# Decoder layer: selective state scan, cross-attention and a feed-forward stage

A Trainium2 kernel in raw Bass, and a series of changes to it. Each change is traced through the code, then its result is given.

The K and V projections run in groups of four heads: the scalar engine copies each weight and context tile to a high part, another engine subtracts to get the low part, and the tensor engine adds three products per chunk in the `acc` banks. The scalar engine copies the sums to `kst` and `vst`, and the sync queue stores them to DRAM scratch. Beside this, a normalised x is transposed through the `misc` banks into `y`, projected to the scan's parameters, turned into `dt_` by a softplus, and scanned on the vector engine three states at a time while gpsimd adds the products into `y`. A software pipeline of 64 steps then handles attention, two per head, and a feed-forward stage closes the layer. Each engine has its own instruction stream, and counting semaphores order every exchange between them.

## The inputs

The reference program's inputs, by name, type and shape:

~~~text
x: float32 [8, 128, 512]
ctx_4096: float32 [8, 128, 512]
mask_BxSxS2_bk0: bool [8, 128, 128]
L0_attn_A_log: float32 [512, 16]
L0_attn_D: float32 [512]
L0_attn_x_proj_w: float32 [48, 512]
L0_attn_dt_proj_w: float32 [512, 16]
L0_attn_dt_proj_b: float32 [512]
L0_xattn_position_bias: float32 [32, 128, 128]
L0_xattn_ln_weight: float32 [512]
L0_xattn_w_q: float32 [4096, 512]
L0_xattn_w_k: float32 [4096, 512]
L0_xattn_w_v: float32 [4096, 512]
L0_xattn_w_out: float32 [512, 4096]
L0_ffn_W: float32 [512, 512]
L0_ffn_b: float32 [512]
L0_ffn_A: float32 [16, 16, 512]
L0_ffn_B: float32 [16, 512, 16]
L0_ffn_probs: float32 [16]
~~~

## The kernel

This version passes the check below. Parts that the changes do not touch are left out, as marked.

~~~python
from contextlib import ExitStack
import concourse.bass as bass
from concourse import mybir
F32 = mybir.dt.float32
F32R = mybir.dt.float32r
BF16 = mybir.dt.bfloat16
U8 = mybir.dt.uint8
ALU = mybir.AluOpType
ACT = mybir.ActivationFunctionType
AX_X = mybir.AxisListType.X
P = 128
B = 8
S = 128
D = 512
C = D // P
T = B * S
H = 32
N = 16
R = 16
RX = R + 2 * N
G = 4
NG = H // G
HB = B // 2
HT = HB * S
KP = 2 * G
V_LN2 = 4
K_LN2 = 2
WARM = 24
KZ = 5
STEPS = 2 * H
TRI = 3
SCANS = N // TRI
REST = N - TRI * SCANS
J = TRI * C
E = 16
ER = E * 16 // P
EPS = 1e-5
MASKED = -1e30
def decoder_layer(nc, a):
    k_dram = nc.dram_tensor("k_scratch", (STEPS, P, HT), F32, kind="Internal").ap()
    v_dram = nc.dram_tensor("v_scratch", (STEPS, P, HT), F32, kind="Internal").ap()
    xp_dram = nc.dram_tensor("xp_scratch", (2, N, T), F32, kind="Internal").ap()
    v_dram_g = v_dram.rearrange("(q h) p x -> q p h x", h=G)
    with ExitStack() as whole:
        def sb(stack, name, shape, dt=F32, side="left"):
            return stack.enter_context(nc.sbuf_tensor(name, shape, dt, side=side))
        acc = whole.enter_context(nc.psum_tensor("acc", [P, 4, 512], F32))
        misc = whole.enter_context(nc.psum_tensor("misc", [P, 4, 512], F32))
# ... lines 49 to 112 left out
        ot_hi = [sb(whole, f"ot_hi{i}", [P, HT], F32R) for i in pair]
        ot_lo = [sb(whole, f"ot_lo{i}", [P, HT], F32R) for i in pair]
        w_tok = w[:, :, :].rearrange("p c (h d) -> p (c h) d", d=D)
        xp_sb = base[:, 0:2, :].rearrange("p h t -> p (h t)")
        ctx_raw = base[:, :, :].rearrange("p (c h) t -> p c (h t)", c=C)
        def sem(name):
            return whole.enter_context(nc.semaphore(name))
        x_in = [sem(f"x_in{i}") for i in range(2)]
        ctx_in = [sem(f"ctx_in{i}") for i in range(C)]
        params_in, x_again, wraw_in = sem("params_in"), sem("x_again"), sem("wraw_in")
        k_stored = [sem(f"k_stored{i}") for i in range(2)]
        v_stored = [sem(f"v_stored{i}") for i in range(2)]
        xp_stored = sem("xp_stored")
        bc_in = [sem(f"bc_in{i}") for i in range(TRI)]
        wq_in = [sem(f"wq_in{i}") for i in pair]
        wo_in = [sem(f"wo_in{i}") for i in pair]
        kb_in = [sem(f"kb_in{i}") for i in pair]
        v_in = [sem(f"v_in{i}") for i in pair]
        ffn_in, out_stored = sem("ffn_in"), sem("out_stored")
        ident_set, ident_done, mask_done = sem("ident_set"), sem("ident_done"), sem("mask_done")
        ctx_hi_done, ctx_lo_done = sem("ctx_hi_done"), sem("ctx_lo_done")
        w_hi_done, w_lo_done = sem("w_hi_done"), sem("w_lo_done")
        k_done, k_evac, v_done, v_evac = sem("k_done"), sem("k_evac"), sem("v_done"), sem("v_evac")
        ln_var, ln_log, ln_exp = sem("ln_var"), sem("ln_log"), sem("ln_exp")
        ln1_done = sem("ln1_done")
        xt_ps, xt_evac, xp_ps, xp_evac, dt_ps = sem("xt_ps"), sem("xt_evac"), sem("xp_ps"), sem("xp_evac"), sem("dt_ps")
        sp_max, sp_abs, sp_exp = sem("sp_max"), sem("sp_abs"), sem("sp_exp")
        sp_log, sp_v, sp_done, u_done = sem("sp_log"), sem("sp_v"), sem("sp_done"), sem("u_done")
        a_exp, a_neg = sem("a_exp"), sem("a_neg")
        y_ready, da_free, da_ready = sem("y_ready"), sem("da_free"), sem("da_ready")
        dbx_done, prod_done = sem("dbx_done"), sem("prod_done")
        yt_ps, x1_done, zn_done, zt_ps = sem("yt_ps"), sem("x1_done"), sem("zn_done"), sem("zt_ps")
        z_hi_done, z_lo_done = sem("z_hi_done"), sem("z_lo_done")
        wq_hi_done, wq_lo_done = sem("wq_hi_done"), sem("wq_lo_done")
# ... lines 147 to 172 left out
        def known(g):
            return isinstance(g, int)
        def runs(g):
            return not known(g) or 0 <= g < STEPS
        def in_count(g, p, n):
            return n * (g // 2 + 1) if known(g) else n // 2 * (g - p) + n
        @block.sync
        def _(sp):
            for c in range(C):
                sp.dma_start(wraw[:, c], a["wk"][0][:, c]).then_inc(ctx_in[c], 16)
                sp.dma_start(ctx_raw[:, c], a["ctxT"][:, c]).then_inc(ctx_in[c], 16)
            for i in range(2):
                sp.dma_start(w_tok[:, HB * i:HB * (i + 1)],
                             a["x"][HB * i:HB * (i + 1)].rearrange("b t d -> t b d")).then_inc(x_in[i], 16)
            for dst, src in ((negA, "A_log"), (dskip, "D"), (dtb, "dt_b"), (xpw, "xp_w"), (dtw, "dt_w"), (lnw, "ln_w")):
                sp.dma_start(dst[:], a[src]).then_inc(params_in, 16)
            sp.dma_start(maskraw[:], a["mask"].rearrange("b q k -> q b k")).then_inc(params_in, 16)
            def k_store(g, j):
                sp.wait_ge(k_evac, KP * g + j + 1)
                sp.dma_start(k_dram[H * (j % 2) + G * g + j // 2], kst[j % 2][:]).then_inc(k_stored[j % 2], 16)
            def v_store(g, q):
                sp.wait_ge(v_evac, B * g + 2 * q + 2)
                sp.dma_start(v_dram_g[NG * (q // 2) + g, :, :, 2 * P * (q % 2):2 * P * (q % 2 + 1)],
                             vst[q % 2][:, :, :, :].rearrange("p h b d -> p h (b d)")).then_inc(v_stored[q % 2], 16)
            def load_w(w_of_group, c):
                sp.dma_start(wraw[:, c], w_of_group[:, c]).then_inc(wraw_in, 16)
            def k_group(g, more, start=3):
                for j in range(KP):
                    k_store(g, j)
                    if more and start <= j < start + C:
                        if j == start:
                            sp.wait_ge(w_lo_done, 2 * g + 1)
                        load_w(a["wk"][g + 1], j - start)
            def v_group(g, more):
                for q in range(4):
                    v_store(g, q)
                    if more and 1 <= q < 3:
                        if q == 1:
                            sp.wait_ge(w_lo_done, 2 * g + 2)
                        for c in range(2 * (q - 1), 2 * q):
                            load_w(a["wv"][g + 1], c)
            sp.wait_ge(ctx_lo_done, C)
            for c in range(C):
                load_w(a["wv"][0], c)
            k_group(0, True, KP - C)
            v_group(0, True)
            sp.wait_ge(dt_ps, C)
            sp.wait_ge(xp_stored, 16)
            sp.dma_start(base[:], a["x"].rearrange("b t d -> t b d")).then_inc(x_again, 16)
            with sp.Fori(1, SCANS + 1) as g:
                k_group(g, True)
                v_group(g, True)
            def load_wq(h, p):
                sp.dma_start(wq_raw[p][:], a["wq"][h]).then_inc(wq_in[p], 16)
            def load_kb(g, h, p):
                sp.dma_start(k_sb[p][:], k_dram[g]).then_inc(kb_in[p], 16)
                sp.dma_start(bias[p][:], a["pbias"][h]).then_inc(kb_in[p], 16)
            k_group(NG - 2, True)
            sp.wait_ge(prod_done, C * N)
            for g in range(2):
                load_wq(g, g)
            v_group(NG - 2, True)
            k_group(NG - 1, False)
            v_store(NG - 1, 0)
            for i in range(2):
                sp.wait_ge(k_stored[i], 16 * KP // 2 * NG)
            sp.wait_ge(v_stored[1], 16 * 2 * (NG - 1))
            sp.wait_ge(v_stored[0], 16 * 2 * (NG - 1) + 16)
            sp.wait_ge(yt_ps, B)
            load_kb(0, 0, 0)
            def head(g, half):
                return g % H if known(g) else g - H * half
# ... lines 245 to 283 left out
        def _(pe):
            def three(out, w_hi, w_lo, m_hi, m_lo, first, last):
                pe.matmul(out, w_hi, m_hi, start=first, stop=False)
                pe.matmul(out, w_hi, m_lo, start=False, stop=False)
                return pe.matmul(out, w_lo, m_hi, start=False, stop=last)
            def k_part(j, bank, c):
                hd, half = slice(j // 2 * P, (j // 2 + 1) * P), slice(j % 2 * HT, (j % 2 + 1) * HT)
                return three(acc[:, bank], wk_hi[:, c, hd], wk_lo[:, c, hd], ctx_hi[:, c, half], ctx_lo[:, c, half],
                             c == 0, c == C - 1)
            def k_sum(g, j):
                pe.wait_ge(k_evac, KP * g + j - 1)
                for c in range(C):
                    mm = k_part(j, j % 2, c)
                mm.then_inc(k_done, 1)
            def v_sum(g, b, first=False):
                if not first or b >= 2:
                    pe.wait_ge(v_evac, B * g + b - 1)
                tok = slice(b * S, (b + 1) * S)
                for c in range(C):
                    mm = three(acc[:, 2 + b % 2], ctx_hi[:, c, tok], ctx_lo[:, c, tok], wv_hi[:, c], wv_lo[:, c],
                               c == 0, c == C - 1)
                mm.then_inc(v_done, 1)
            pe.wait_ge(ident_done, 1)
            for i in range(WARM):
                pe.transpose(misc[:, i % 4, 0:P], ident[:], ident[:])
            for c in range(C):
                pe.wait_ge(ctx_hi_done, c + 1)
                for j in range(4):
                    w_part, m_part = slice(j // 2 * P, (j // 2 + 1) * P), slice(j % 2 * HT, (j % 2 + 1) * HT)
                    pe.matmul(acc[:, j], wk_hi[:, c, w_part], ctx_hi[:, c, m_part], start=(c == 0), stop=False)
                pe.wait_ge(ctx_lo_done, c + 1)
                for j in range(4):
                    w_part, m_part = slice(j // 2 * P, (j // 2 + 1) * P), slice(j % 2 * HT, (j % 2 + 1) * HT)
                    pe.matmul(acc[:, j], wk_hi[:, c, w_part], ctx_lo[:, c, m_part], start=False, stop=False)
                    mm = pe.matmul(acc[:, j], wk_lo[:, c, w_part], ctx_hi[:, c, m_part], start=False, stop=(c == C - 1))
                    if c == C - 1:
                        mm.then_inc(k_done, 1)
            def k_sum_0(j):
                pe.wait_ge(k_evac, j - 3 if j < 6 else j - 1)
                for c in range(C):
                    mm = k_part(j, j % 2, c)
                mm.then_inc(k_done, 1)
            def dt_proj(c):
                if c >= 2:
                    pe.wait_ge(sp_abs, c - 1)
                for half in range(2):
                    mm = pe.matmul(misc[:, 2 * (c % 2) + half], dtw[:, c * P:(c + 1) * P],
                                   xp_sb[0:R, half * HT:(half + 1) * HT], start=True, stop=True)
                mm.then_inc(dt_ps, 1)
            def x_chunk(c):
                if c >= 2:
                    pe.wait_ge(xt_evac, c - 1)
                for b in range(B):
                    if c == 0:
                        pe.wait_ge(ln1_done, b + 1)
                    mm = pe.transpose(misc[:, 2 * (c % 2) + b // HB, b % HB * S:(b % HB + 1) * S],
                                      w_tok[:, b, c * P:(c + 1) * P], ident[:])
                mm.then_inc(xt_ps, 1)
            k_sum_0(4)
            k_sum_0(5)
            x_chunk(0)
            x_chunk(1)
            k_sum_0(6)
            x_chunk(2)
            x_chunk(3)
            k_sum_0(7)
            pe.wait_ge(params_in, 16 * 7)
            pe.wait_ge(xt_evac, C)
            for half in range(2):
                for c in range(C):
                    mm = pe.matmul(misc[0:RX, half], xpw[:, c], y[:, c, half * HT:(half + 1) * HT],
                                   start=(c == 0), stop=(c == C - 1))
            mm.then_inc(xp_ps, 1)
            pe.wait_ge(w_lo_done, 1)
            v_sum(0, 0, True)
            pe.wait_ge(xp_evac, 1)
            for c in range(2):
                dt_proj(c)
            v_sum(0, 1, True)
            for c in range(2, C):
                dt_proj(c)
            for b in range(2, B):
                v_sum(0, b, True)
            def k_group(g, js):
                pe.wait_ge(w_lo_done, 2 * g)
                for j in js:
                    k_sum(g, j)
            def v_group(g, bs=range(B)):
                pe.wait_ge(w_lo_done, 2 * g + 1)
                for b in bs:
                    v_sum(g, b)
# ... lines 375 to 402 left out
            def weff_sum_of(c):
                if c == 0:
                    pe.wait_ge(eb_done, ER)
                    pe.wait_ge(q_evac, STEPS)
                else:
                    pe.wait_ge(weff_sum, c)
                for e in range(ER):
                    mm = pe.matmul(psQ, ea_sb[:, e, c * P:(c + 1) * P], eb_sb[:, e], start=(e == 0), stop=(e == ER - 1))
                mm.then_inc(weff_ps, 1)
            def f_input(half, *free):
                bank = acc if half else misc
                for c in range(C):
                    pe.wait_ge(*free[c])
                    for b in range(HB):
                        if c == 0:
                            pe.wait_ge(ln3_done, half * HB + b + 1)
                        mm = pe.transpose(bank[:, c, b * S:(b + 1) * S], xn[:, half * HB + b, c * P:(c + 1) * P], ident[:])
                    mm.then_inc(zf_ps, 1)
            def step(g, par, half):
# ... lines 422 to 453 left out
                if runs(g - 3):
                    h = (g - 3) % H if known(g) else 1
                    q = 1 - p
                    if known(g) and g == 3:
                        pe.wait_ge(k_evac, KP * NG)
                        pe.wait_ge(v_evac, B * NG)
                    pe.wait_ge(ot_lo_done, g - 2)
# ... lines 461 to 476 left out
            def behind(g):
                if g <= 2:
                    v_group(NG - 1, range(2 * g + 2, 2 * g + 4))
# ... lines 480 to 496 left out
        def _(act):
            def inverse_root(n, part):
                act.wait_ge(ln_var, n)
                act.activation(tmp8[:, part], var[:, part], ACT.Ln).then_inc(ln_log, 1)
                act.wait_ge(ln_log, n)
                act.activation(rstd[:, part], tmp8[:, part], ACT.Exp, scale=-0.5).then_inc(ln_exp, 1)
            def split_w(m, hi):
                act.wait_ge(wraw_in, 16 * C * m)
                act.activation(hi[:], wraw[:], ACT.Copy).then_inc(w_hi_done, 1)
            def k_copy(g, j, first=False):
                act.wait_ge(k_done, KP * g + j + 1)
                if not first or j >= 2:
                    act.wait_ge(k_stored[j % 2], 16 * (KP // 2 * g + j // 2))
                bank = j if first and j < 4 else j % 2
                act.activation(kst[j % 2][:], acc[:, bank], ACT.Copy).then_inc(k_evac, 1)
            def v_copy(g, b, first=False):
                act.wait_ge(v_done, B * g + b + 1)
                q = b // 2
                if not first or q >= 2:
                    act.wait_ge(v_stored[q % 2], 16 * (2 * g + q // 2))
                act.activation(vst[q % 2][:, :, b % 2], acc[:, 2 + b % 2].rearrange("p (h d) -> p h d", d=P),
                               ACT.Copy).then_inc(v_evac, 1)
            def dA_exp(g, t, c):
                act.wait_ge(da_free, J * (g - 1) + C * t + c + 1)
                act.activation(dA[c % 2][:, :, 1:S], dt_[:, c].rearrange("p (b s) -> p b s", s=S)[:, :, 1:S],
                               ACT.Exp, scale=negA[:, c, bass.ds(TRI * (g - 1) + t, 1)]).then_inc(da_ready, 1)
            def load_bc(n, i):
                act.dma_start(bc[i][:], xp_dram[:, n].partition_broadcast(P)).then_inc(bc_in[i], 16)
            def group(g, states, bc_loads, v_before, between):
                steps = [(t, c) for t in range(states) for c in range(C)]
                copies = [(k_copy, j) for j in range(KP)] + [(v_copy, b) for b in range(B)]
                for i, (copy, j) in enumerate(copies):
                    if i == 1:
                        act.wait_ge(v_done, B * g)
                        split_w(2 * g + 1, wv_hi)
                    if i == KP:
                        act.wait_ge(k_done, KP * g + KP)
                        split_w(2 * g + 2, wk_hi)
                    if i == KP + v_before:
                        between()
                    if i % 4 != 3 and steps:
                        t, c = steps.pop(0)
                        dA_exp(g, t, c)
                        if c == C - 1 and t < bc_loads:
                            load_bc(TRI * (g - 1) + t + 2, (t + 2) % TRI)
                    copy(g, j)
            def nothing():
                pass
            for c in range(C):
                act.wait_ge(ctx_in[c], 32)
                act.activation(wk_hi[:, c], wraw[:, c], ACT.Copy)
                act.activation(ctx_hi[:, c], ctx_raw[:, c], ACT.Copy).then_inc(ctx_hi_done, 1)
            for j in range(2):
                k_copy(0, j, True)
            inverse_root(1, slice(0, B))
            for j in range(2, 5):
                k_copy(0, j, True)
            split_w(1, wv_hi)
            k_copy(0, 5, True)
            def x_copy(c):
                act.wait_ge(xt_ps, c + 1)
                act.activation(y[:, c].rearrange("p (h t) -> p h t", t=HT), misc[:, 2 * (c % 2):2 * (c % 2) + 2],
                               ACT.Copy).then_inc(xt_evac, 1)
            x_copy(0)
            x_copy(1)
            k_copy(0, 6, True)
            x_copy(2)
            x_copy(3)
            k_copy(0, 7, True)
            act.wait_ge(params_in, 16 * 7)
            act.activation(negA[:], negA[:], ACT.Exp).then_inc(a_exp, 1)
            act.wait_ge(a_exp, 1)
            act.activation(negA[:], negA[:], ACT.Copy, scale=-1.0).then_inc(a_neg, 1)
            act.wait_ge(xp_ps, 1)
            act.activation(xp_sb[0:RX, :].rearrange("p (h t) -> p h t", t=HT), misc[0:RX, 0:2], ACT.Copy).then_inc(xp_evac, 1)
            act.wait_ge(xp_evac, 1)
            act.dma_start(xp_dram.rearrange("a n t -> (a n) t"), xp_sb[R:RX, :]).then_inc(xp_stored, 16)
            act.wait_ge(k_done, KP)
            split_w(2, wk_hi)
            v_copy(0, 0, True)
            def softplus_exp(c):
                act.wait_ge(sp_max, c + 1)
                act.activation(w[:, c].rearrange("p (h t) -> p h t", t=HT), misc[:, 2 * (c % 2):2 * (c % 2) + 2], ACT.Abs,
                               bias=dtb[:, c:c + 1]).then_inc(sp_abs, 1)
                act.wait_ge(sp_abs, c + 1)
                act.activation(w[:, c], w[:, c], ACT.Exp, scale=-1.0).then_inc(sp_exp, 1)
            def softplus_log(c):
                act.wait_ge(sp_exp, c + 1)
                act.activation(u[:, c], w[:, c], ACT.Ln, bias=1.0).then_inc(sp_log, 1)
            softplus_exp(0)
            softplus_exp(1)
            v_copy(0, 1, True)
            softplus_exp(2)
            softplus_exp(3)
            softplus_log(0)
            v_copy(0, 2, True)
            softplus_log(1)
            softplus_log(2)
# ... lines 595 to 614 left out
            def split_wq(g, p):
                act.wait_ge(wq_in[p], in_count(g, p, 16))
                if not known(g) or g > 1:
                    act.wait_ge(q_done, g - 1)
                act.activation(wq_hi[p][:], wq_raw[p][:], ACT.Copy).then_inc(wq_hi_done, 1)
            def split_wo(g, p):
                act.wait_ge(wo_in[p], in_count(g, p, 16))
                if not known(g) or g > 1:
                    act.wait_ge(o_done, g - 1)
                act.activation(wo_hi[p][:], wo_raw[p][:], ACT.Copy).then_inc(wo_hi_done, 1)
            def z_split(c):
                act.wait_ge(zt_ps, c + 1)
                act.activation(z_hi[:, c].rearrange("p (h t) -> p h t", t=HT), misc[:, 2 * (c % 2):2 * (c % 2) + 2], ACT.Copy,
                               scale=lnw[:, c:c + 1]).then_inc(z_hi_done, 1)
# ... lines 629 to 636 left out
            def step(g, par, half):
                p = par % 2
                if runs(g):
                    act.wait_ge(q_done, g + 1)
                    if not known(g) or g > 1:
                        act.wait_ge(s_done, g - 1)
                    act.activation(q_sb[p][:], psQ, ACT.Copy).then_inc(q_evac, 1)
                if runs(g) and runs(g + 1):
                    split_wq(g + 1, 1 - p)
# ... lines 646 to 656 left out
                if runs(g - 2):
                    act.wait_ge(pv_done, g - 1)
                    if not known(g) or g > 3:
                        act.wait_ge(o_done, g - 3)
                    act.activation(ot_hi[p][:], psO, ACT.Copy).then_inc(ot_hi_done, 1)
                if known(g) and g == STEPS - 2:
                    inverse_root(4, slice(0, HB))
                if known(g) and g == STEPS:
                    high_weff(range(2))
            def high_weff(cs):
                for c in cs:
                    act.wait_ge(weff_sum, c + 1)
                    act.activation(weff_hi[:, c], ffn_w[:, c], ACT.Copy).then_inc(weff_hi_done, 1)
            def behind(g):
                if g <= 2:
                    for b in range(2 * g + 2, 2 * g + 4):
                        v_copy(NG - 1, b)
            pipeline(act, step, behind)
            high_weff(range(3, C))
            for half in range(2):
                bank = acc if half else misc
                for c in range(C):
                    act.wait_ge(zf_ps, C * half + c + 1)
                    act.activation(zf_hi[:, c, half * HT:(half + 1) * HT], bank[:, c], ACT.Copy).then_inc(zf_hi_done, 1)
                if half == 0:
                    inverse_root(5, slice(HB, B))
        @block.vector
        def _(dve):
            links = [0]
            def link(ins):
                links[0] += 1
                ins.then_inc(dve_chain, 1)
                dve.wait_ge(dve_chain, links[0])
            def moments(tile, bs):
                for b in bs:
                    last = dve.bn_stats(stats[:, b], tile[:, b])
                link(last)
                for b in bs:
                    last = dve.bn_aggr(mv[:, b], stats[:, b])
                link(last)
            def refine(n, part):
                dve.wait_ge(ln_exp, n)
                link(dve.tensor_tensor(tmp8[:, part], rstd[:, part], rstd[:, part], ALU.mult))
                link(dve.tensor_tensor(tmp8[:, part], tmp8[:, part], var[:, part], ALU.mult))
                link(dve.tensor_scalar(tmp8[:, part], tmp8[:, part], -0.5, 1.5, ALU.mult, ALU.add))
                link(dve.tensor_tensor(rstd[:, part], rstd[:, part], tmp8[:, part], ALU.mult))
            def norm(out, tile, b):
                return dve.tensor_scalar(out, tile, mv[:, b, 0:1], rstd[:, b:b + 1], ALU.subtract, ALU.mult)
            for c in range(C):
                dve.wait_ge(ctx_hi_done, c + 1)
                dve.tensor_tensor(wk_lo[:, c], wraw[:, c], wk_hi[:, c].bitcast(F32), ALU.subtract)
                dve.tensor_tensor(ctx_lo[:, c], ctx_raw[:, c], ctx_hi[:, c].bitcast(F32), ALU.subtract).then_inc(ctx_lo_done, 1)
            everyone = slice(0, B)
            for i in range(2):
                dve.wait_ge(x_in[i], 16)
                moments(w_tok, range(HB * i, HB * (i + 1)))
            dve.tensor_scalar(var[:], mv[:, :, 1], EPS, None, ALU.add).then_inc(ln_var, 1)
            refine(1, everyone)
            for b in range(B):
                norm(w_tok[:, b], w_tok[:, b], b).then_inc(ln1_done, 1)
            dve.wait_ge(params_in, 16 * 7)
            dve.tensor_scalar(maskadd[:], maskraw[:], 1.0, -MASKED, ALU.subtract, ALU.mult).then_inc(mask_done, 1)
            dve.tensor_reduce(anykey[:], maskraw[:], AX_X, ALU.max).then_inc(mask_done, 1)
            def softplus_max(c):
                dve.wait_ge(dt_ps, c + 1)
                dve.tensor_scalar(dt_[:, c].rearrange("p (h t) -> p h t", t=HT), misc[:, 2 * (c % 2):2 * (c % 2) + 2],
                                  dtb[:, c:c + 1], 0.0, ALU.add, ALU.max).then_inc(sp_max, 1)
            def rest_of_one(c):
                e, v = w[:, c], v_tile[c]
                dve.wait_ge(sp_exp, c + 1)
                link(dve.tensor_scalar(v, e, 1.0, -1.0, ALU.add, ALU.add))
                dve.tensor_tensor(v, e, v, ALU.subtract).then_inc(sp_v, 1)
            def softplus_sum(c):
                v = v_tile[c]
                dve.wait_ge(sp_v, c + 1)
                dve.wait_ge(sp_log, c + 1)
                link(dve.tensor_tensor(v, v, u[:, c], ALU.add))
                dve.tensor_tensor(dt_[:, c], dt_[:, c], v, ALU.add).then_inc(sp_done, 1)
                dve.wait_ge(sp_done, c + 1)
                dve.tensor_tensor(u[:, c], dt_[:, c], y[:, c], ALU.mult).then_inc(u_done, 1)
            v_tile = [dA[c][:, :, :].rearrange("p b s -> p (b s)") for c in range(2)] + [bc[2][:, c] for c in range(2)]
            softplus_max(0)
            softplus_max(1)
            rest_of_one(0)
            softplus_max(2)
            rest_of_one(1)
            softplus_max(3)
            rest_of_one(2)
            rest_of_one(3)
            for c in range(C):
                softplus_sum(c)
                if c < 2:
                    dve.memset(dA[c][:, :, 0:1], 0.0).then_inc(da_free, 1)
            def dbx(g, t, c):
                j = J * (g - 1) + C * t + c
                dve.wait_ge(y_ready, j + 1)
                if c == 0:
                    dve.wait_ge(bc_in[t], 16 * g)
                dve.tensor_tensor(w[:, c], u[:, c], bc[t][:, 0], ALU.mult).then_inc(dbx_done, 1)
            def scan_step(g, t, c):
                j = J * (g - 1) + C * t + c
                dve.wait_ge(dbx_done, j + 1)
                dve.wait_ge(da_ready, j + 1)
                dve.tensor_tensor_scan(w[:, c], dA[c % 2][:, :, :].rearrange("p b s -> p (b s)"), w[:, c], 0.0,
                                       ALU.mult, ALU.add).then_inc(da_free, 1)
            def times_c(g, t, c):
                j = J * (g - 1) + C * t + c
                dve.wait_ge(da_free, j + 3)
                dve.tensor_tensor(w[:, c], w[:, c], bc[t][:, 1], ALU.mult).then_inc(prod_done, 1)
            def states(g, count):
                steps = [(g, t, c) for t in range(count) for c in range(C)]
                dbx(*steps[0])
                for i, now in enumerate(steps):
                    if i + 1 < len(steps):
                        dbx(*steps[i + 1])
                    if i:
                        times_c(*steps[i - 1])
                    scan_step(*now)
                times_c(*steps[-1])
# ... lines 776 to 779 left out
            for b in range(B):
                dve.wait_ge(yt_ps, b + 1)
                dve.tensor_tensor(base[:, b], base[:, b], misc[:, b % 4], ALU.add).then_inc(x1_done, 1)
            dve.wait_ge(x1_done, B)
            moments(base, range(B))
# ... lines 785 to 797 left out
            for b in range(B):
                dve.tensor_scalar(w_tok[:, b], w_tok[:, b], rstd[:, b:b + 1], None, ALU.mult).then_inc(zn_done, 1)
            for c in range(C):
                dve.wait_ge(z_hi_done, c + 1)
                dve.scalar_tensor_tensor(z_lo[:, c].rearrange("p (h t) -> p h t", t=HT), misc[:, 2 * (c % 2):2 * (c % 2) + 2],
                                         lnw[:, c:c + 1], z_hi[:, c].bitcast(F32).rearrange("p (h t) -> p h t", t=HT),
                                         ALU.mult, ALU.subtract).then_inc(z_lo_done, 1)
            def step(g, par, half):
                p = par % 2
                if runs(g - 2):
# ... lines 808 to 810 left out
                    dve.wait_ge(rec_done, g - 1)
                    dve.tensor_tensor(rec[p][:], rec[p][:], anykey[:, sh * HB:(sh + 1) * HB], ALU.mult).then_inc(recv_done, 1)
                    dve.wait_ge(recv_done, g - 1)
                    dve.tensor_tensor(prob[p][:], prob[p][:], rec[p][:, :].unsqueeze(2).to_broadcast([P, HB, S]),
                                      ALU.mult).then_inc(p_ready, 1)
                    if known(g) and g >= STEPS:
                        sum_weff(2 * (g - STEPS))
# ... lines 818 to 821 left out
                if runs(g - 1):
# ... lines 823 to 828 left out
                    dve.wait_ge(sb_done, g)
                    dve.tensor_reduce(negm[q][:], prob[q][:], AX_X, ALU.max, negate=True).then_inc(mx_done, 1)
                if known(g):
                    if g - 3 == H - 1:
# ... lines 833 to 843 left out
                if runs(g - 2):
                    dve.wait_ge(ot_hi_done, g - 1)
                    dve.tensor_tensor(ot_lo[p][:], psO, ot_hi[p][:].bitcast(F32), ALU.subtract).then_inc(ot_lo_done, 1)
            def add_sums(half):
                dve.wait_ge(o_done, (half + 1) * H)
                for b in range(HB):
                    dve.tensor_tensor(base[:, half * HB + b], base[:, half * HB + b], acc[:, b], ALU.add).then_inc(x2_done, 1)
            def sum_weff(c):
                dve.wait_ge(weff_ps, c + 1)
                dve.tensor_tensor(ffn_w[:, c], ffn_w[:, c], psQ, ALU.add).then_inc(weff_sum, 1)
            def low_weff(cs):
                for c in cs:
                    dve.wait_ge(weff_hi_done, c + 1)
                    dve.tensor_tensor(weff_lo[:, c], ffn_w[:, c], weff_hi[:, c].bitcast(F32), ALU.subtract).then_inc(weff_lo_done, 1)
            def moments_3(half):
                part = slice(half * HB, (half + 1) * HB)
                dve.wait_ge(x2_done, (half + 1) * HB)
                moments(base, range(half * HB, (half + 1) * HB))
                dve.tensor_scalar(var[:, part], mv[:, part, 1], EPS, None, ALU.add).then_inc(ln_var, 1)
            def norm_3(bs):
                if bs[0] % HB == 0:
                    refine(4 + bs[0] // HB, slice(bs[0], bs[0] + HB))
                for b in bs:
                    norm(xn[:, b], base[:, b], b).then_inc(ln3_done, 1)
            def f_split(half):
                bank = acc if half else misc
                for c in range(C):
                    dve.wait_ge(zf_hi_done, C * half + c + 1)
                    dve.tensor_tensor(zf_lo[:, c, half * HT:(half + 1) * HT], bank[:, c],
                                      zf_hi[:, c, half * HT:(half + 1) * HT].bitcast(F32), ALU.subtract).then_inc(zf_lo_done, 1)
            def finish(bs):
                for b in bs:
                    dve.wait_ge(bias_added, b + 1)
                    dve.wait_ge(f_done, b + 1)
                    dve.tensor_tensor(base[:, b], base[:, b], misc[:, b % HB], ALU.add).then_inc(out_ready, 1)
            pipeline(dve, step)
            low_weff(range(2, C))
            f_split(0)
            add_sums(1)
            moments_3(1)
            norm_3(range(HB, B))
            finish(range(2))
            f_split(1)
            finish(range(2, B))
        @block.gpsimd
        def _(pool):
            pool.memset(ident[:], 0.0).then_inc(ident_set, 1)
            pool.wait_ge(ident_set, 1)
            pool.affine_select(out=ident[:], in_=ident[:], compare_op=ALU.not_equal, fill=1.0, base=0,
                               pattern=[[-1, P]], channel_multiplier=1).then_inc(ident_done, 1)
            def low_w(m, hi, lo):
                pool.wait_ge(w_hi_done, m)
                pool.tensor_tensor(lo[:], wraw[:], hi[:].bitcast(F32), ALU.subtract).then_inc(w_lo_done, 1)
            def add_y(g, t, c):
                j = J * (g - 1) + C * t + c
                pool.wait_ge(prod_done, j + 1)
                pool.tensor_tensor(y[:, c], y[:, c], w[:, c], ALU.add).then_inc(y_ready, 1)
            def y_start(c):
                pool.wait_ge(u_done, c + 1)
                pool.tensor_scalar(y[:, c], y[:, c], dskip[:, c:c + 1], 1.0, ALU.mult, ALU.mult).then_inc(y_ready, 1)
            low_w(1, wv_hi, wv_lo)
            low_w(2, wk_hi, wk_lo)
            pool.wait_ge(params_in, 16 * 7)
            for c in range(C):
                y_start(c)
            with pool.Fori(1, SCANS + 1) as g:
                low_w(2 * g + 1, wv_hi, wv_lo)
                for i in range(J):
                    if i == J // 2:
                        low_w(2 * g + 2, wk_hi, wk_lo)
                    add_y(g, i // C, i % C)
            low_w(2 * NG - 3, wv_hi, wv_lo)
            for c in range(C * REST):
                add_y(NG - 2, c // C, c % C)
            low_w(2 * NG - 2, wk_hi, wk_lo)
            low_w(2 * NG - 1, wv_hi, wv_lo)
            def low_wq(g, p):
                pool.wait_ge(wq_hi_done, g + 1)
                pool.tensor_tensor(wq_lo[p][:], wq_raw[p][:], wq_hi[p][:].bitcast(F32), ALU.subtract).then_inc(wq_lo_done, 1)
            low_wq(0, 0)
            def step(g, par, half):
# ... lines 925 to 927 left out
                if runs(g):
                    sh = g // H if known(g) else half
                    if known(g) and g == 0:
                        pool.wait_ge(mask_done, 1)
                    pool.wait_ge(kb_in[p], in_count(g, p, 32))
                    if not known(g) or g >= 2:
                        pool.wait_ge(sb_done, g - 1)
                    pool.tensor_tensor(bm[p][:], bias[p][:, :].unsqueeze(1).to_broadcast([P, HB, S]),
                                       maskadd[:, sh * HB:(sh + 1) * HB], ALU.add).then_inc(bm_done, 1)
                if runs(g - 2):
                    pool.wait_ge(wo_hi_done, g - 1)
                    pool.tensor_tensor(wo_lo[p][:], wo_raw[p][:], wo_hi[p][:].bitcast(F32), ALU.subtract).then_inc(wo_lo_done, 1)
            def step_and_tail(g, par, half):
                step(g, par, half)
                if known(g) and g == H:
                    pool.wait_ge(ffn_in, 16 * 6)
                    for e in range(ER):
                        pool.tensor_scalar(eb_sb[:, e], eb_sb[:, e], eprob[:, e:e + 1], 1.0, ALU.mult, ALU.mult).then_inc(eb_done, 1)
                if known(g) and STEPS <= g <= STEPS + 1:
                    add_bias(0, range(2 * (g - STEPS), 2 * (g - STEPS) + 2))
            def add_bias(half, bs):
                pool.wait_ge(ln3_done, (half + 1) * HB)
                for b in bs:
                    b += half * HB
                    pool.tensor_tensor(base[:, b], base[:, b], ffn_b[:], ALU.add).then_inc(bias_added, 1)
            pipeline(pool, step_and_tail)
            add_bias(1, range(HB))
def kernel(**inputs):
# ... lines 956 to 959 left out
    def chunks(m):
        m = np.asarray(m)
        return m.reshape(m.shape[0] // P, P, -1).transpose(1, 0, 2)
    def groups(m, heads):
        m = np.asarray(m)
        return m.reshape(H // heads, heads * P, C, P).transpose(0, 3, 2, 1)
# ... lines 966 to 988 left out
    for name, v in arrays.items():
        v = np.ascontiguousarray(v)
        given[f"in_{name}"] = v
        a[name] = nc.dram_tensor(f"in_{name}", v.shape, mybir.dt.from_np(v.dtype), kind="ExternalInput").ap()
    a["out"] = nc.dram_tensor("out_x", x.shape, F32, kind="ExternalOutput").ap()
# ... lines 994 to 997 left out
~~~

## The check

Each version is built for the chip and then run in the instruction-level simulator with its race detector on. The run must end, and the outputs must be finite and agree with the reference within bounds. A version can fail by a data race (a PSUM bank conflict among them), a semaphore race, a deadlock, NaN or inf, wrong values, a read of memory that it has not written, or a refusal by the build. The simulator fills memory that was never written with NaN and refuses most reads of bytes that still belong to an earlier tile.

## Change 1, to the kernel above

~~~diff
--- before.py
+++ after.py
@@ -131,6 +131,7 @@
         ffn_in, out_stored = sem("ffn_in"), sem("out_stored")
         ident_set, ident_done, mask_done = sem("ident_set"), sem("ident_done"), sem("mask_done")
         ctx_hi_done, ctx_lo_done = sem("ctx_hi_done"), sem("ctx_lo_done")
+        wk_hi_0, wk_lo_0 = sem("wk_hi_0"), sem("wk_lo_0")
         w_hi_done, w_lo_done = sem("w_hi_done"), sem("w_lo_done")
         k_done, k_evac, v_done, v_evac = sem("k_done"), sem("k_evac"), sem("v_done"), sem("v_evac")
         ln_var, ln_log, ln_exp = sem("ln_var"), sem("ln_log"), sem("ln_exp")
@@ -211,8 +212,8 @@
                             sp.wait_ge(w_lo_done, 2 * g + 2)
                         for c in range(2 * (q - 1), 2 * q):
                             load_w(a["wv"][g + 1], c)
-            sp.wait_ge(ctx_lo_done, C)
             for c in range(C):
+                sp.wait_ge(wk_lo_0, c + 1)
                 load_w(a["wv"][0], c)
             k_group(0, True, KP - C)
             v_group(0, True)
@@ -312,6 +313,7 @@
                     w_part, m_part = slice(j // 2 * P, (j // 2 + 1) * P), slice(j % 2 * HT, (j % 2 + 1) * HT)
                     pe.matmul(acc[:, j], wk_hi[:, c, w_part], ctx_hi[:, c, m_part], start=(c == 0), stop=False)
                 pe.wait_ge(ctx_lo_done, c + 1)
+                pe.wait_ge(wk_lo_0, c + 1)
                 for j in range(4):
                     w_part, m_part = slice(j // 2 * P, (j // 2 + 1) * P), slice(j % 2 * HT, (j % 2 + 1) * HT)
                     pe.matmul(acc[:, j], wk_hi[:, c, w_part], ctx_lo[:, c, m_part], start=False, stop=False)
@@ -332,28 +334,33 @@
                 mm.then_inc(dt_ps, 1)
             def x_chunk(c):
                 if c >= 2:
-                    pe.wait_ge(xt_evac, c - 1)
+                    pe.wait_ge(xt_evac, c)
                 for b in range(B):
                     if c == 0:
                         pe.wait_ge(ln1_done, b + 1)
-                    mm = pe.transpose(misc[:, 2 * (c % 2) + b // HB, b % HB * S:(b % HB + 1) * S],
+                    mm = pe.transpose(misc[:, 2 * min(c, 1) + b // HB, b % HB * S:(b % HB + 1) * S],
                                       w_tok[:, b, c * P:(c + 1) * P], ident[:])
                 mm.then_inc(xt_ps, 1)
+            def x_proj(c):
+                pe.wait_ge(xt_evac, c + 1)
+                for half in range(2):
+                    mm = pe.matmul(misc[0:RX, half], xpw[:, c], y[:, c, half * HT:(half + 1) * HT],
+                                   start=(c == 0), stop=(c == C - 1))
+                if c == C - 1:
+                    mm.then_inc(xp_ps, 1)
             k_sum_0(4)
             k_sum_0(5)
             x_chunk(0)
             x_chunk(1)
             k_sum_0(6)
             x_chunk(2)
+            pe.wait_ge(params_in, 16 * 7)
+            x_proj(0)
+            x_proj(1)
             x_chunk(3)
+            x_proj(2)
+            x_proj(3)
             k_sum_0(7)
-            pe.wait_ge(params_in, 16 * 7)
-            pe.wait_ge(xt_evac, C)
-            for half in range(2):
-                for c in range(C):
-                    mm = pe.matmul(misc[0:RX, half], xpw[:, c], y[:, c, half * HT:(half + 1) * HT],
-                                   start=(c == 0), stop=(c == C - 1))
-            mm.then_inc(xp_ps, 1)
             pe.wait_ge(w_lo_done, 1)
             v_sum(0, 0, True)
             pe.wait_ge(xp_evac, 1)
@@ -544,8 +551,10 @@
                 pass
             for c in range(C):
                 act.wait_ge(ctx_in[c], 32)
-                act.activation(wk_hi[:, c], wraw[:, c], ACT.Copy)
+                act.activation(wk_hi[:, c], wraw[:, c], ACT.Copy).then_inc(wk_hi_0, 1)
                 act.activation(ctx_hi[:, c], ctx_raw[:, c], ACT.Copy).then_inc(ctx_hi_done, 1)
+            act.wait_ge(ident_done, 1)
+            act.activation(anykey[:, 0:1], ident[:, 0:1], ACT.Ln, bias=1.0)
             for j in range(2):
                 k_copy(0, j, True)
             inverse_root(1, slice(0, B))
@@ -555,14 +564,13 @@
             k_copy(0, 5, True)
             def x_copy(c):
                 act.wait_ge(xt_ps, c + 1)
-                act.activation(y[:, c].rearrange("p (h t) -> p h t", t=HT), misc[:, 2 * (c % 2):2 * (c % 2) + 2],
+                act.activation(y[:, c].rearrange("p (h t) -> p h t", t=HT), misc[:, 2 * min(c, 1):2 * min(c, 1) + 2],
                                ACT.Copy).then_inc(xt_evac, 1)
             x_copy(0)
             x_copy(1)
             k_copy(0, 6, True)
             x_copy(2)
             x_copy(3)
-            k_copy(0, 7, True)
             act.wait_ge(params_in, 16 * 7)
             act.activation(negA[:], negA[:], ACT.Exp).then_inc(a_exp, 1)
             act.wait_ge(a_exp, 1)
@@ -571,7 +579,7 @@
             act.activation(xp_sb[0:RX, :].rearrange("p (h t) -> p h t", t=HT), misc[0:RX, 0:2], ACT.Copy).then_inc(xp_evac, 1)
             act.wait_ge(xp_evac, 1)
             act.dma_start(xp_dram.rearrange("a n t -> (a n) t"), xp_sb[R:RX, :]).then_inc(xp_stored, 16)
-            act.wait_ge(k_done, KP)
+            k_copy(0, 7, True)
             split_w(2, wk_hi)
             v_copy(0, 0, True)
             def softplus_exp(c):
@@ -704,7 +712,6 @@
                 return dve.tensor_scalar(out, tile, mv[:, b, 0:1], rstd[:, b:b + 1], ALU.subtract, ALU.mult)
             for c in range(C):
                 dve.wait_ge(ctx_hi_done, c + 1)
-                dve.tensor_tensor(wk_lo[:, c], wraw[:, c], wk_hi[:, c].bitcast(F32), ALU.subtract)
                 dve.tensor_tensor(ctx_lo[:, c], ctx_raw[:, c], ctx_hi[:, c].bitcast(F32), ALU.subtract).then_inc(ctx_lo_done, 1)
             everyone = slice(0, B)
             for i in range(2):
@@ -891,6 +898,9 @@
             pool.wait_ge(ident_set, 1)
             pool.affine_select(out=ident[:], in_=ident[:], compare_op=ALU.not_equal, fill=1.0, base=0,
                                pattern=[[-1, P]], channel_multiplier=1).then_inc(ident_done, 1)
+            for c in range(C):
+                pool.wait_ge(wk_hi_0, c + 1)
+                pool.tensor_tensor(wk_lo[:, c], wraw[:, c], wk_hi[:, c].bitcast(F32), ALU.subtract).then_inc(wk_lo_0, 1)
             def low_w(m, hi, lo):
                 pool.wait_ge(w_hi_done, m)
                 pool.tensor_tensor(lo[:], wraw[:], hi[:].bitcast(F32), ALU.subtract).then_inc(w_lo_done, 1)
~~~

The change moves the first wk_lo subtraction to gpsimd, signalled through wk_hi_0 and wk_lo_0, interleaves x_proj(c) with transposes whose misc banks change, adds an early Ln into anykey, and moves k_copy(0, 7) later. Two things are to be checked: whether each load into wraw[:, c] follows that chunk's last reader, and whether misc banks 0 and 1 keep the x_proj sums until xp_evac.

`wraw[:, c]` has two readers in the first group: the scalar copy into `wk_hi[:, c]`, which increments `wk_hi_0`, and the gpsimd subtraction into `wk_lo[:, c]`, which waits for `wk_hi_0` at c + 1 and increments `wk_lo_0`. The sync queue waits for `wk_lo_0` at c + 1 before `load_w(a["wv"][0], c)`. That count needs subtraction c, which needs copy c, so both reads are over.

`x_chunk(0)` fills misc banks 0 and 1, and `2 * min(c, 1)` puts chunks 1, 2 and 3 in banks 2 and 3. Chunks 2 and 3 wait for `xt_evac` at c, so the chunk before is drained. `x_proj(0)` starts the sums after `x_copy(0)` has emptied banks 0 and 1. The Trainium skill's page "PSUM — Partial Sum Buffer" limits a start's clearing to its own bank, so `x_chunk(3)` leaves the sums alone, and `dt_proj(0)` writes there only after `xp_evac` 1.

The moved `k_copy(0, 7, True)` waits for `k_done` 8, the count of the wait it replaces, and `xp_ps` comes from `x_proj(3)`, ahead of `k_sum_0(7)`. The vector engine's `tensor_reduce` into `anykey` comes after its wait for `ln_exp` 1, which the scalar queue raises behind the early Ln.

Verdict: it passes the check.

Result: the version passed the check.

## Change 2, on top of change 1

~~~diff
--- before.py
+++ after.py
@@ -354,13 +354,15 @@
             x_chunk(1)
             k_sum_0(6)
             x_chunk(2)
+            x_chunk(3)
+            k_sum_0(7)
             pe.wait_ge(params_in, 16 * 7)
-            x_proj(0)
-            x_proj(1)
-            x_chunk(3)
-            x_proj(2)
-            x_proj(3)
-            k_sum_0(7)
+            pe.wait_ge(xt_evac, C)
+            for half in range(2):
+                for c in range(C):
+                    mm = pe.matmul(misc[0:RX, half], xpw[:, c], y[:, c, half * HT:(half + 1) * HT],
+                                   start=(c == 0), stop=(c == C - 1))
+            mm.then_inc(xp_ps, 1)
             pe.wait_ge(w_lo_done, 1)
             v_sum(0, 0, True)
             pe.wait_ge(xp_evac, 1)
@@ -739,8 +741,6 @@
                 dve.wait_ge(sp_log, c + 1)
                 link(dve.tensor_tensor(v, v, u[:, c], ALU.add))
                 dve.tensor_tensor(dt_[:, c], dt_[:, c], v, ALU.add).then_inc(sp_done, 1)
-                dve.wait_ge(sp_done, c + 1)
-                dve.tensor_tensor(u[:, c], dt_[:, c], y[:, c], ALU.mult).then_inc(u_done, 1)
             v_tile = [dA[c][:, :, :].rearrange("p b s -> p (b s)") for c in range(2)] + [bc[2][:, c] for c in range(2)]
             softplus_max(0)
             softplus_max(1)
@@ -753,6 +753,7 @@
             for c in range(C):
                 softplus_sum(c)
                 if c < 2:
+                    dve.wait_ge(sp_done, c + 1)
                     dve.memset(dA[c][:, :, 0:1], 0.0).then_inc(da_free, 1)
             def dbx(g, t, c):
                 j = J * (g - 1) + C * t + c
@@ -909,6 +910,8 @@
                 pool.wait_ge(prod_done, j + 1)
                 pool.tensor_tensor(y[:, c], y[:, c], w[:, c], ALU.add).then_inc(y_ready, 1)
             def y_start(c):
+                pool.wait_ge(sp_done, c + 1)
+                pool.tensor_tensor(u[:, c], dt_[:, c], y[:, c], ALU.mult).then_inc(u_done, 1)
                 pool.wait_ge(u_done, c + 1)
                 pool.tensor_scalar(y[:, c], y[:, c], dskip[:, c:c + 1], 1.0, ALU.mult, ALU.mult).then_inc(y_ready, 1)
             low_w(1, wv_hi, wv_lo)
~~~

The change returns the xp_w projection to one block after k_sum_0(7), and moves the product of dt_ and y into u from the vector engine's softplus_sum to gpsimd's y_start. Two things are to be checked: whether every reader and writer of u[:, c] is ordered by sp_done, u_done and y_ready, and whether k_sum_0(7) and the projection can both finish with k_copy(0, 7) placed after xp_evac.

`u[:, c]` is first written by `softplus_log(c)`, which increments `sp_log`. The vector engine waits for that, reads `u[:, c]` in a `link` that waits for its own completion, and then issues the add into `dt_[:, c]` that increments `sp_done`. `y_start(c)` waits for `sp_done` at c + 1, writes the product into `u[:, c]`, waits for `u_done` at c + 1, scales `y[:, c]` and increments `y_ready`. The first `dbx` on chunk c reads `u[:, c]` after `y_ready` reaches c + 1. Each access follows the one before it. The `sp_done` wait added before the memset of `dA[c]` keeps `v_tile[c]` until the add has read it.

`k_sum_0(7)` writes acc bank 1 and waits for `k_evac` 6, which `k_copy(0, 5, True)` supplies before `x_copy(0)`; it does not need the eighth copy. The projection waits for `xt_evac` 4, given by `x_copy(3)`, and for the parameters. Its `xp_ps` releases the scalar engine to `xp_evac`.

Only then comes `k_copy(0, 7, True)`, whose `k_done` 8 was already raised by `k_sum_0(7)`. The next writer of bank 1, `k_sum(1, 1)`, waits for `k_evac` 8, so that sum stays until it is copied.

Verdict: it passes the check.

Result: the version passed the check.

## Change 3, to the kernel above

~~~diff
--- before.py
+++ after.py
@@ -332,7 +332,7 @@
                 mm.then_inc(dt_ps, 1)
             def x_chunk(c):
                 if c >= 2:
-                    pe.wait_ge(xt_evac, c - 1)
+                    pe.wait_ge(xt_evac, c)
                 for b in range(B):
                     if c == 0:
                         pe.wait_ge(ln1_done, b + 1)
~~~

The change raises the xt_evac count for which x_chunk(c) waits from c - 1 to c when c is at least 2. Two things are to be checked: whether xt_evac can reach c before x_chunk(c) has run, given the order of x_copy and k_copy on the scalar engine, and whether the misc banks that x_chunk(c) writes have been drained by then.

The scalar queue holds `x_copy(0)`, `x_copy(1)`, `k_copy(0, 6, True)`, `x_copy(2)`, `x_copy(3)`. `x_chunk(2)` waits for `xt_evac` 2, from the first two copies, which need `xt_ps` 1 and 2 from chunks ahead of it on the tensor queue. `x_chunk(3)` waits for 3. `x_copy(2)` needs `xt_ps` 3 from `x_chunk(2)` and stands behind `k_copy(0, 6, True)`, which needs `k_done` 7 and `k_stored[0]` 48. `k_sum_0(6)`, issued before `x_chunk(2)`, gives the seventh `k_done`; the stores of j = 0, 2 and 4 give 48 and need `k_evac` 5. Neither count depends on the chunk that waits for it.

`x_chunk(2)` writes misc banks 0 and 1, last read by `x_copy(0)`. `x_chunk(3)` writes banks 2 and 3, last read by `x_copy(1)`. The Trainium skill's page "PSUM — Partial Sum Buffer" states that the scalar queue is strict FIFO, so count 2 includes `x_copy(0)` and count 3 includes `x_copy(1)`. Both pairs of banks are drained before they are overwritten.

Verdict: it passes the check.

Result: the version passed the check.

## Change 4, on top of change 1

~~~diff
--- before.py
+++ after.py
@@ -579,7 +579,7 @@
             act.activation(xp_sb[0:RX, :].rearrange("p (h t) -> p h t", t=HT), misc[0:RX, 0:2], ACT.Copy).then_inc(xp_evac, 1)
             act.wait_ge(xp_evac, 1)
             act.dma_start(xp_dram.rearrange("a n t -> (a n) t"), xp_sb[R:RX, :]).then_inc(xp_stored, 16)
-            k_copy(0, 7, True)
+            act.wait_ge(k_done, KP)
             split_w(2, wk_hi)
             v_copy(0, 0, True)
             def softplus_exp(c):
~~~

The change replaces k_copy(0, 7, True), which stands after the xp_dram store on the scalar engine, by a wait for k_done to reach KP. Two things are to be checked: whether split_w(2, wk_hi) overwrites wk_hi only after the last group-0 matmul has read it, and whether k_evac reaches every count for which k_store and k_sum wait.

`split_w(2, wk_hi)` rewrites `wk_hi`, whose last group-0 reader is `k_sum_0(7)`, the eighth increment of `k_done`. The new `act.wait_ge(k_done, KP)` asks for 8, so the overwrite stays behind that read.

`k_evac` is incremented by `k_copy` alone, and the calls for group 0 are now j = 0 to 6: seven increments. On the sync queue `k_group(0, True, KP - C)` calls `k_store(0, j)` and then, for j = 4 to 7, loads chunk j - 4 of `a["wk"][1]`. `k_store(0, 7)` waits for `k_evac` 8 and holds back the load of chunk 3.

`wraw_in` thus has 64 from the four `wv` chunks and 48 from three `wk` chunks, 112 in all, while `split_w(2, wk_hi)` waits for 16 * 4 * 2 = 128. The Trainium skill's page "PSUM — Partial Sum Buffer" makes the scalar queue strict FIFO, so no later `k_copy` can supply the eighth `k_evac`: scalar waits for sync, and sync for scalar. `softplus_exp(0)` is stuck behind too, which leaves the vector engine on `sp_exp` 1.

Verdict: it deadlocks.

Result: the version deadlocked.

~~~text
DeadlockException: Deadlock detected!
simulate(): machine quiescent with 63 timeline(s) still parked — deadlock:
  core 0 I-2698: parked on SemWait { wait: SyncWait { sync_type: semaphore, id: 108, ant_name: Some("wraw_in"), wait_mode: sem_ge_imm, wait_value: Some(128), wait_reg: None }, receive_overhead_ns: 8 }
  core 0 I-2700: parked on DeviceAcquire { device: Engine { engine: Activation, component: WAIT_STAGE }, role: OTHER, parts: DeviceParts { mask: 65535, mode: 0 } }
  core 0 I-2702: parked on DeviceAcquire { device: Engine { engine: Activation, component: WAIT_STAGE }, role: OTHER, parts: DeviceParts { mask: 65535, mode: 0 } }
  core 0 I-2704: parked on DeviceAcquire { device: Engine { engine: Activation, component: WAIT_STAGE }, role: OTHER, parts: DeviceParts { mask: 65535, mode: 0 } }
[cut]
~~~
